# A change to a kernel

A Trainium2 kernel in Tile for eight cores. Each change is traced through the code before it is run; then its result is given, and at the end why.

## The inputs

From the reference program:

~~~python
kernel_name = 'mk_adaln_d1_jaxref_r4_a360af'
~~~

The reference program's inputs, by name, type and shape, before any split over the cores:

~~~text
L0_attn_x: bfloat16 [4, 1024, 512]
L0_attn_w_qkv: bfloat16 [1536, 512]
L0_attn_w_proj: bfloat16 [512, 512]
L0_attn_b_proj: bfloat16 [512]
L0_ffn_gate_w: bfloat16 [8, 512]
L0_ffn_router_bias: bfloat16 [8]
L0_ffn_W1: bfloat16 [8, 512, 352]
L0_ffn_W3: bfloat16 [8, 512, 352]
L0_ffn_W2: bfloat16 [8, 352, 512]
L0_ffn_sw1: bfloat16 [704, 512]
L0_ffn_sw3: bfloat16 [704, 512]
L0_ffn_sw2: bfloat16 [512, 704]
L0_c: bfloat16 [4, 512]
L0_wmod: bfloat16 [512, 3072]
~~~

## The kernel

This version passes the check below.

~~~python
from concourse import mybir
import concourse.bass as bass
from concourse.kernels.custom_comms.operand import get_peer_info
from concourse.libnrt import ArmIdentity, PhysicalAddress, TRN2_NUM_CORES_PER_NODE, logical_to_physical_core_id
ACT = mybir.ActivationFunctionType
ALU = mybir.AluOpType
ET = mybir.EngineType
BF = mybir.dt.bfloat16
F32 = mybir.dt.float32
F32R = mybir.dt.float32r
U32 = mybir.dt.uint32
def input_shard_spec():
    return {
        "L0_attn_x": (("core_a", "core_b"), "hbm", None),
        "L0_c": (("core_a", "core_b"), None),
    }
def bass_arm(k):
    return ArmIdentity(k, n=TRN2_NUM_CORES_PER_NODE)
def root_of(arm):
    return PhysicalAddress.from_phys(logical_to_physical_core_id(arm.logical - arm.logical % 8, arm.node_id_4), node_id=arm.node_id_4)
def kernel(tc, ins, outs):
    nc = tc.nc
    out = outs[0][:, :, :].rearrange("b n c -> (b n) c")
    x_in = ins["L0_attn_x"][0]
    GROUPS = [list(range(8))]
    with (
        tc.sbuf_pool(name="wp", bufs=1) as wp,
        tc.sbuf_pool(name="act", bufs=1) as ap,
        tc.psum_pool(name="ps", bufs=1) as ps,
        tc.manual_schedule(engines={ET.PE, ET.Pool, ET.DVE, ET.Activation}),
    ):
        def mm(shape=(128, 512), dt=F32):
            return ps.tile(list(shape), dt, name="mm", tag="mm", bufs=4)
        def tp(shape, dt):
            return ps.tile(list(shape), dt, name="tp", tag="tp", bufs=2)
        def sm(shape):
            return ps.tile(list(shape), F32, name="sm", tag="sm", bufs=2)
        x = ap.tile([128, 4, 512], BF, name="x", tag="x")
        nc.sync.dma_start(out=x[:], in_=x_in.rearrange("(t p) c -> p t c", p=128))
        cc = ap.tile([128, 4], BF, name="cc")
        nc.scalar.dma_start(out=cc[:], in_=ins["L0_c"][0].rearrange("(k p) -> p k", p=128), allow_slow_non_contiguous=True)
        wq_n = ap.tile([128, 12, 512], BF, name="wq_n", tag="t24")
        wmod = ap.tile([128, 4, 3072], BF, name="wmod", tag="wmod")
        wpj_n = ap.tile([128, 4, 512], BF, name="wpj_n", tag="wpj_n")
        wq_v = ins["L0_attn_w_qkv"][:, :].rearrange("(o p) c -> p o c", p=128)
        wmod_v = ins["L0_wmod"][:, :].rearrange("(k p) n -> p k n", p=128)
        nc.sync.dma_start(out=wq_n[:, 4:8], in_=wq_v[:, 4:8])
        nc.scalar.dma_start(out=wmod[:, :, 0:1024], in_=wmod_v[:, :, 0:1024])
        nc.sync.dma_start(out=wq_n[:, 8:12], in_=wq_v[:, 8:12])
        nc.scalar.dma_start(out=wq_n[:, 0:4], in_=wq_v[:, 0:4])
        nc.sync.dma_start(out=wpj_n[:], in_=ins["L0_attn_w_proj"][:, :].rearrange("(o p) c -> p o c", p=128))
        bp1 = ap.tile([1, 512], BF, name="bp1")
        nc.sync.dma_start(out=bp1[:], in_=ins["L0_attn_b_proj"][:].rearrange("(o c) -> o c", o=1))
        nc.sync.dma_start(out=wmod[:, :, 1024:1536], in_=wmod_v[:, :, 1024:1536])
        rbB = ap.tile([128, 8], BF, name="rbB")
        nc.sync.dma_start(out=rbB[:], in_=ins["L0_ffn_router_bias"][:].partition_broadcast(128))
        gw_n = ap.tile([8, 512], BF, name="gw_n")
        nc.sync.dma_start(out=gw_n[:], in_=ins["L0_ffn_gate_w"][:, :])
        nc.sync.dma_start(out=wmod[:, :, 1536:3072], in_=wmod_v[:, :, 1536:3072])
        sw2_n = ap.tile([128, 4, 704], BF, name="sw2_n", tag="hs")
        nc.sync.dma_start(out=sw2_n[:], in_=ins["L0_ffn_sw2"][:, :].rearrange("(o p) c -> p o c", p=128))
        idf = wp.tile([128, 128], F32, name="idf")
        nc.gpsimd.memset(idf[:], 0.0)
        nc.gpsimd.affine_select(out=idf[:], in_=idf[:], compare_op=ALU.not_equal, fill=1.0, base=0,
                                pattern=[[-1, 128]], channel_multiplier=1)
        idb = wp.tile([128, 128], BF, name="idb")
        nc.gpsimd.tensor_copy(idb[:], idf[:])
        iota8 = wp.tile([128, 8], F32, name="iota8")
        nc.gpsimd.iota(iota8[:], pattern=[[1, 8]], base=0, channel_multiplier=0, allow_small_or_imprecise_dtypes=True)
        oneb = wp.tile([128, 128], BF, name="oneb")
        nc.gpsimd.memset(oneb[:], 1.0)
        ltri = wp.tile([128, 128], BF, name="ltri")
        nc.gpsimd.affine_select(out=ltri[:], in_=oneb[:], compare_op=ALU.is_gt, fill=0.0, base=0,
                                pattern=[[1, 128]], channel_multiplier=-1)
        one8 = wp.tile([128, 8], F32, name="one8")
        nc.gpsimd.memset(one8[:], 1.0)
        mhalf = wp.tile([128, 1], F32, name="mhalf")
        nc.gpsimd.memset(mhalf[:], -0.5)
        warm = ap.tile([128, 1], F32, name="warm")
        nc.scalar.activation(warm[:], mhalf[:], ACT.Silu)
        zsc = ap.tile([128, 4, 1536], BF, name="zsc")
        cs = ap.tile([128, 4], F32, name="cs")
        nc.scalar.activation(cs[:], cc[:], ACT.Silu)
        def ln_stats(src, name):
            st = ap.tile([128, 4, 6], F32, name=name + "st")
            mv = ap.tile([128, 4, 2], F32, name=name + "mv")
            rs = ap.tile([128, 4], F32, name=name + "rs")
            nm = ap.tile([128, 4], F32, name=name + "nm")
            return st, mv, rs, nm
        def ln_a(src, bufs, t):
            st, mv, rs, nm = bufs
            nc.vector.bn_stats(st[:, t, :], src)
            nc.vector.bn_aggr(mv[:, t, :], st[:, t, :])
            nc.vector.tensor_scalar_add(mv[:, t, 1:2], mv[:, t, 1:2], 1e-5)
            nc.gpsimd.tensor_tensor(rs[:, t:t + 1], mv[:, t, 1:2], mhalf[:], ALU.pow)
        def ln_b(src, dst, bufs, t):
            st, mv, rs, nm = bufs
            nc.vector.scalar_tensor_tensor(nm[:, t:t + 1], mv[:, t, 0:1], -1.0, rs[:, t:t + 1], ALU.mult, ALU.mult)
            nc.scalar.activation(dst[:, t, :], src, ACT.Identity, bias=nm[:, t:t + 1], scale=rs[:, t:t + 1])
        z1 = ap.tile([128, 4, 512], F32, name="z1", tag="z")
        b1 = ln_stats(x, "l1")
        st1, mv1, rs1, nm1 = b1
        for t in range(4):
            nc.vector.bn_stats(st1[:, t, :], x[:, t, :])
            nc.vector.bn_aggr(mv1[:, t, :], st1[:, t, :])
        nc.vector.tensor_scalar_add(mv1[:, :, 1], mv1[:, :, 1], 1e-5)
        nc.gpsimd.tensor_tensor(rs1[:], mv1[:, :, 1], mhalf[:].to_broadcast([128, 4]), ALU.pow)
        nc.gpsimd.memset(zsc[:, :, 1024:1536], 0.0)
        def keep_warm(n, pf=None):
            pf = mm() if pf is None else pf
            for _ in range(n):
                nc.tensor.matmul(pf[:, 0:128], oneb[:], idb[:], start=True, stop=True)
        wqT = ap.tile([128, 4, 1536], F32R, name="wqT", tag="wqT")
        flip = [0]
        def evac(dst, src):
            flip[0] ^= 1
            if flip[0]:
                nc.vector.tensor_copy(dst, src)
            else:
                nc.scalar.copy(dst, src)
        def trans_w(nat, nblk, dst, tail=None):
            sizes = [128] * nblk
            if tail:
                sizes[-1] = tail
            for k in range(4):
                for b0 in range(0, nblk, 8):
                    bl = list(range(b0, min(b0 + 8, nblk)))
                    pt = tp([128, 1024], BF)
                    n = 0
                    for b in bl:
                        s = sizes[b]
                        nc.tensor.transpose(pt[:, n:n + s], nat[0:s, b, k * 128:(k + 1) * 128], idb[0:s, 0:s])
                        n += s
                    nc.scalar.copy(dst[:, k, b0 * 128:b0 * 128 + n], pt[:, 0:n])
        def trans_q(j):
            for k in range(4):
                pt = mm((128, 512), BF)
                for o in range(4):
                    nc.tensor.transpose(pt[:, o * 128:(o + 1) * 128], wq_n[:, 4 * j + o, k * 128:(k + 1) * 128], idb[:])
                evac(wqT[:, k, j * 512:(j + 1) * 512], pt[:])
        keep_warm(24)
        trans_q(1)
        keep_warm(12)
        chl = ap.tile([128, 4, 2], BF, name="chl")
        nc.vector.tensor_copy(chl[:, :, 0], cs[:])
        nc.vector.tensor_tensor(chl[:, :, 1], cs[:], chl[:, :, 0], ALU.subtract)
        nc.vector.scalar_tensor_tensor(nm1[:], mv1[:, :, 0], -1.0, rs1[:], ALU.mult, ALU.mult)
        for t in range(4):
            if t % 2:
                nc.vector.tensor_scalar(z1[:, t, :], x[:, t, :], rs1[:, t:t + 1], nm1[:, t:t + 1], ALU.mult, ALU.add)
            else:
                nc.scalar.activation(z1[:, t, :], x[:, t, :], ACT.Identity, bias=nm1[:, t:t + 1], scale=rs1[:, t:t + 1])
        modc = ap.tile([128, 5, 4], F32, name="modc")
        pms = ap.tile([128, 5, 4, 2], F32, name="pms")
        def mods_mm(lo, hi, cp):
            pm = sm([128, 5, 4, 2])
            for i in range(lo, hi):
                j = (0, 1, 3, 4, 5)[i]
                for m in range(4):
                    for k in range(4):
                        nc.tensor.matmul(pm[:, i, m, :], wmod[:, k, j * 512 + m * 128:j * 512 + (m + 1) * 128],
                                         chl[:, k, :], start=k == 0, stop=k == 3)
            cp(pms[:, lo:hi], pm[:, lo:hi])
        def mods_fin(lo, hi):
            nc.vector.tensor_tensor(modc[:, lo:hi], pms[:, lo:hi, :, 0], pms[:, lo:hi, :, 1], ALU.add)
            for i in (1, 3):
                if lo <= i < hi:
                    nc.vector.tensor_scalar_add(modc[:, i, :], modc[:, i, :], 1.0)
        mods_mm(0, 2, nc.vector.tensor_copy)
        mods_fin(0, 2)
        hT = ap.tile([128, 4, 512], F32R, name="hT", tag="tC")
        for k in range(4):
            pt = mm()
            for t in range(4):
                nc.tensor.transpose(pt[:, t * 128:(t + 1) * 128], z1[:, t, k * 128:(k + 1) * 128], idf[:])
            if k % 2:
                nc.vector.tensor_scalar(hT[:, k, :], pt[:], modc[:, 1, k:k + 1], modc[:, 0, k:k + 1], ALU.mult, ALU.add)
            else:
                nc.scalar.activation(hT[:, k, :], pt[:], ACT.Identity, bias=modc[:, 0, k:k + 1], scale=modc[:, 1, k:k + 1])
        trans_q(2)
        self_f = ap.tile([48, 4, 4, 32], F32, name="self_f", tag="w2k", bufs=2)
        nc.gpsimd.memset(self_f[:], 0.0)
        for b0 in (0, 32):
            nc.gpsimd.affine_select(out=self_f[:], in_=self_f[:], compare_op=ALU.not_equal, fill=1.0, base=-b0,
                                    pattern=[[-4, 4], [-1, 4], [0, 32]], channel_multiplier=1)
        selr = wp.tile([48, 4, 128], F32R, name="selr")
        nc.vector.tensor_copy(selr[:], self_f[:].rearrange("r c h i -> r c (h i)"))
        rdr = ap.tile([48, 512], F32R, name="rdr", tag="rdr")
        nc.vector.memset(rdr[:].bitcast(F32), 0.0)
        crep = ap.tile([128, 4, 2, 128], BF, name="crep", tag="c2k")
        nc.vector.tensor_copy(crep[:], chl[:].unsqueeze(3).to_broadcast([128, 4, 2, 128]))
        ks = ap.tile([128, 4, 512], F32R, name="ks", tag="tA")
        ksa = ap.tile([128, 512], F32, name="ksa", tag="w2k", bufs=2)
        ksr = ap.tile([128, 512], F32R, name="ksr", tag="w2k", bufs=2)
        vs = ap.tile([128, 4, 512], F32R, name="vs", tag="tB")
        for t in range(4):
            pk = mm()
            for k in range(4):
                nc.tensor.matmul(pk[:], hT[:, k, t * 128:(t + 1) * 128], wqT[:, k, 512:1024], start=k == 0, stop=k == 3)
            nc.vector.tensor_relu(ks[:, t, :], pk[:])
            if t:
                nc.gpsimd.tensor_tensor(ksr[:] if t == 3 else ksa[:], ksa[:] if t > 1 else ks[:, 0, :], ks[:, t, :], ALU.add)
            pv = mm()
            for k in range(4):
                nc.tensor.matmul(pv[:], hT[:, k, t * 128:(t + 1) * 128], wqT[:, k, 1024:1536], start=k == 0, stop=k == 3)
            nc.scalar.copy(vs[:, t, :], pv[:])
        onesr = ap.tile([128, 128], F32R, name="onesr")
        nc.vector.tensor_copy(onesr[:], oneb[:])
        pay = ap.tile([128, 4, 34], F32, name="pay")
        pvk = mm()
        pks = sm([128, 4, 2])
        for c in range(4):
            cs_ = slice(c * 128, (c + 1) * 128)
            for t in range(4):
                nc.tensor.matmul(pvk[:, cs_], vs[:, t, cs_], ks[:, t, cs_], start=t == 0, stop=t == 3)
        for c in range(4):
            nc.tensor.matmul(pks[:, c, :], ksr[:, c * 128:(c + 1) * 128], onesr[:, 0:2], start=True, stop=True)
        pvk4 = pvk[:].rearrange("p (c q) -> p c q", c=4)
        for h in range(4):
            r = slice(32 * h, 32 * h + 32)
            nc.vector.tensor_copy(pay[r, :, 0:32], pvk4[r, :, r])
        nc.vector.tensor_copy(pay[:, :, 32:34], pks[:])
        every = ap.tile([128, 8, 136], F32, name="every", tag="every")
        with tc.collective(replica_groups=GROUPS, shared_outs=[every[:]], sems=1) as cl:
            (rs_,) = cl.sems
            inc = cl.remote_dma_broadcast_einops(every[:], pay[:].rearrange("p c f -> p (c f)"), remote_sem=rs_, repeat="R p f -> S p R f")
            cl.wait_inc(rs_, inc, acquire=[every[:]])
        BDf = ap.tile([128, 4, 128], F32, name="BDf", tag="tA")
        nc.gpsimd.memset(BDf[:], 0.0)
        KSf = ap.tile([128, 64], F32, name="KSf")
        nc.gpsimd.memset(KSf[:], 0.0)
        pg = mm()
        n = 0
        for k in range(4):
            for s in range(2):
                nc.tensor.matmul(pg[:], crep[:, k, s, :], wmod[:, k, 1024:1536], start=n == 0, stop=n == 7)
                n += 1
        gg = wp.tile([128, 512], F32, name="gg")
        mag = ap.tile([128, 512], F32, name="mag", tag="w2k", bufs=2)
        sg = ap.tile([128, 512], F32, name="sg", tag="w2k", bufs=2)
        nc.scalar.copy(gg[:], pg[:])
        nc.vector.tensor_scalar(mag[:], gg[:], 0.25, 0.25, ALU.max, ALU.subtract)
        nc.vector.tensor_scalar(sg[:], gg[:], 0.0, 0.5, ALU.is_ge, ALU.mult)
        nc.vector.tensor_scalar(gg[:], gg[:], -0.25, None, ALU.min)
        nc.gpsimd.tensor_tensor(mag[:], mag[:], sg[:], ALU.add)
        nc.gpsimd.tensor_tensor(gg[:], gg[:], mag[:], ALU.add)
        trans_q(0)
        mods_mm(2, 5, nc.scalar.copy)
        BD = ap.tile([128, 4, 128], F32R, name="BD", tag="c2k")
        KS = ap.tile([128, 64], F32R, name="KS")
        ev = every[:].rearrange("p r (c f) -> p r c f", c=4)
        tot = ap.tile([128, 4, 34], F32, name="tot")
        both = ap.tile([128, 2, 136], F32, name="both")
        pid = nc.vector.partition_id()
        pb = nc.vector.snap((pid // 2) * 2, min_val=0, max_val=6)
        nc.vector.tensor_copy(both[:], every[:, bass.ds(pb, 2), :])
        nc.vector.tensor_tensor(tot[:].rearrange("p c f -> p (c f)"), both[:, 0, :], both[:, 1, :], ALU.add)
        for h in range(4):
            r = slice(32 * h, 32 * h + 32)
            nc.vector.tensor_copy(BDf[r, :, r], tot[r, :, 0:32])
            nc.vector.tensor_copy(KSf[r, h:64:20], tot[r, :, 32])
        nc.vector.tensor_copy(KS[:], KSf[:])
        nc.vector.tensor_copy(BD[:], BDf[:])
        qT = ap.tile([128, 4, 512], F32R, name="qT", tag="tD")
        for o in range(4):
            pq = mm()
            for k in range(4):
                nc.tensor.matmul(pq[:], wqT[:, k, o * 128:(o + 1) * 128], hT[:, k, :], start=k == 0, stop=k == 3)
            nc.scalar.activation(qT[:, o, :], pq[:], ACT.Relu)
        wpT = ap.tile([128, 4, 512], F32R, name="wpT", tag="z")
        trans_w(wpj_n, 4, wpT)
        x2 = ap.tile([128, 4, 512], F32, name="x2", tag="tC")
        gab = ap.tile([1, 512], F32R, name="gab", tag="w2k", bufs=2)
        nc.gpsimd.tensor_tensor(gab[:], gg[0:1, :], bp1[:], ALU.mult)
        gT = wp.tile([128, 4, 8], BF, name="gT")
        pgt = tp([128, 32], BF)
        for k in range(4):
            nc.tensor.transpose(pgt[:, k * 8:(k + 1) * 8], gw_n[:, k * 128:(k + 1) * 128], idb[0:8, 0:8])
        nc.vector.tensor_copy(gT[:], pgt[:].rearrange("p (k e) -> p k e", k=4))
        s13 = ap.tile([128, 2, 4, 704], BF, name="s13", tag="s13")
        s1T, s3T = s13[:, 0], s13[:, 1]
        swn = ap.tile([128, 12, 512], BF, name="swn", tag="t24")
        for i, nme in enumerate(("sw1", "sw3")):
            src = ins["L0_ffn_" + nme]
            nc.sync.dma_start(out=swn[:, 6 * i:6 * i + 5, :], in_=src[0:640, :].rearrange("(o p) c -> p o c", p=128))
            nc.sync.dma_start(out=swn[0:64, 6 * i + 5, :], in_=src[640:704, :])
        s2T = wp.tile([128, 6, 512], BF, name="s2T")
        def sw_group(g, cp):
            pt = ps.tile([128, 704], BF, name="sm", tag="sm", bufs=2)
            if g < 8:
                for b in range(6):
                    n = 128 if b < 5 else 64
                    nc.tensor.transpose(pt[:, b * 128:b * 128 + n], swn[0:n, 6 * (g // 4) + b, (g % 4) * 128:(g % 4 + 1) * 128], idb[0:n, 0:n])
                cp(s13[:, g // 4, g % 4, :], pt[:])
            else:
                f = g - 8
                w = 128 if f < 5 else 64
                for o in range(4):
                    nc.tensor.transpose(pt[0:w, o * 128:(o + 1) * 128], sw2_n[:, o, f * 128:f * 128 + w], idb[:])
                cp(s2T[0:w, f, :], pt[0:w, 0:512])
        W1f = ap.tile([128, 8 * 1408 + 32], BF, name="W1f", tag="wmod")
        W1 = W1f[:, 0:8 * 1408].rearrange("p (e k h) -> p e k h", e=8, k=4)
        W3f = wp.tile([128, 8 * 1408 + 32], BF, name="W3f")
        W3 = W3f[:, 0:8 * 1408].rearrange("p (e k h) -> p e k h", e=8, k=4)
        W2 = ap.tile([128, 8, 3, 512], BF, name="W2", tag="wqT")
        for e in range(8):
            nc.sync.dma_start(out=W1[:, e], in_=ins["L0_ffn_W1"][e].rearrange("(k p) h -> p k h", p=128))
            nc.sync.dma_start(out=W3[:, e], in_=ins["L0_ffn_W3"][e].rearrange("(k p) h -> p k h", p=128))
            nc.sync.dma_start(out=W2[:, e, 0:2, :], in_=ins["L0_ffn_W2"][e, 0:256, :].rearrange("(k p) h -> p k h", p=128))
            nc.sync.dma_start(out=W2[0:96, e, 2, :], in_=ins["L0_ffn_W2"][e, 256:352, :])
        nc.gpsimd.memset(W2[96:128, :, 2, :], 0.0)
        pdt = sm([16, 512])
        for c in range(4):
            nc.tensor.matmul(pdt[:], KS[:, c * 16:(c + 1) * 16], qT[:, c, :], start=c == 0, stop=c == 3)
        dts = ap.tile([16, 512], F32, name="dts", tag="w2k", bufs=2)
        nc.scalar.copy(dts[:], pdt[:])
        M = ap.tile([128, 4, 512], F32R, name="M", tag="tA")
        pMs = []
        for c in range(4):
            pM = mm()
            nc.tensor.matmul(pM[:], BD[:, c, :], wpT[:, c, :], start=True, stop=True)
            pMs.append(pM)
        pden = sm([128, 4, 16])
        for t in range(4):
            nc.tensor.transpose(pden[:, t, :], dts[:, t * 128:(t + 1) * 128], idf[0:16, 0:16])
        rden = ap.tile([128, 4, 16], F32, name="rden")
        nc.vector.tensor_scalar_add(rden[:], pden[:], 1e-15)
        nc.vector.reciprocal(rden[:], rden[:])
        mtmp = ap.tile([128, 2, 512], F32, name="mtmp", tag="hl")
        for c in (2, 3):
            nc.scalar.copy(mtmp[:, c - 2, :], pMs[c][:])
            nc.gpsimd.tensor_tensor(M[:, c, :], mtmp[:, c - 2, :], gg[:], ALU.mult)
        for c in (0, 1):
            nc.vector.tensor_tensor(M[:, c, :], pMs[c][:], gg[:], ALU.mult)
        sw_group(0, nc.scalar.copy)
        prd = tp([16, 512], F32)
        for t in range(4):
            nc.tensor.transpose(prd[:, t * 128:(t + 1) * 128], rden[:, t, :], idf[:])
        nc.scalar.copy(rdr[0:16, :], prd[:])
        nc.vector.tensor_tensor(rdr[32:48, :], prd[:], rdr[0:16, :], ALU.subtract)
        sw_group(1, nc.scalar.copy)
        sw_group(2, nc.scalar.copy)
        sw_group(3, nc.scalar.copy)
        qn = ap.tile([128, 4, 512], F32R, name="qn", tag="tB")
        for c in range(4):
            pB = mm()
            nc.tensor.matmul(pB[:], selr[:, c, :], rdr[:], start=True, stop=True)
            if c:
                nc.vector.tensor_tensor(qn[:, c, :], pB[:], qT[:, c, :], ALU.mult)
            else:
                qtmp = ap.tile([128, 512], F32, name="qtmp", tag="w2k", bufs=2)
                nc.scalar.copy(qtmp[:], pB[:])
                nc.gpsimd.tensor_tensor(qn[:, c, :], qtmp[:], qT[:, c, :], ALU.mult)
        for g in (4, 5):
            sw_group(g, nc.scalar.copy)
        mods_fin(2, 5)
        gbc = wp.tile([128, 4], F32, name="gbc")
        gbt = ap.tile([128, 2, 4], F32, name="gbt")
        nc.vector.tensor_scalar(gbt[:, 0, :], modc[:, 4, :], -1.0, 0.25, ALU.mult, ALU.max)
        nc.vector.tensor_tensor(gbt[:, 0, :], modc[:, 4, :], gbt[:, 0, :], ALU.max)
        nc.vector.tensor_scalar(gbt[:, 1, :], modc[:, 4, :], 0.0, 2.0, ALU.is_ge, ALU.mult)
        nc.vector.scalar_tensor_tensor(gbc[:], gbt[:, 1, :], 1.0, gbt[:, 0, :], ALU.subtract, ALU.mult)
        for o in range(4):
            nc.scalar.activation(sw2_n[:, o, :], sw2_n[:, o, :], ACT.Copy, scale=gbc[:, o:o + 1])
        z2 = ap.tile([128, 4, 512], F32, name="z2", tag="z")
        b2 = ln_stats(x2, "l2")
        z2b = ap.tile([128, 4, 512], BF, name="z2b", tag="every")
        hh = ap.tile([128, 4, 512], BF, name="hh")
        hl = ap.tile([128, 4, 512], BF, name="hl", tag="hl")
        pas = []
        plg = sm([128, 4, 8])
        def attn(t):
            pa = mm()
            pas.append(pa)
            nc.tensor.matmul(pa[:], idb[:], x[:, t, :], start=True, stop=False)
            nc.tensor.matmul(pa[:], onesr[0:1, :], gab[:], start=False, stop=False)
            for c in (1, 2, 3, 0):
                nc.tensor.matmul(pa[:], qn[:, c, t * 128:(t + 1) * 128], M[:, c, :], start=False, stop=c == 0)
            ln_a(pa[:], b2, t)
        def transposed(t):
            pt = tp([128, 4, 128], F32) if t != 2 else sm([128, 4, 128])
            for k in range(4):
                nc.tensor.transpose(pt[:, k, :], z2[:, t, k * 128:(k + 1) * 128], idf[:])
            hm = ap.tile([128, 4, 128], F32, name="hm", tag="c2k" if t == 2 else "w2k", bufs=1 if t == 2 else 2)
            ts = slice(t * 128, (t + 1) * 128)
            for k in range(4):
                if t == 2:
                    nc.vector.tensor_scalar(hm[:, k, :], pt[:, k, :], modc[:, 3, k:k + 1], modc[:, 2, k:k + 1], ALU.mult, ALU.add)
                else:
                    nc.scalar.activation(hm[:, k, :], pt[:, k, :], ACT.Identity, bias=modc[:, 2, k:k + 1], scale=modc[:, 3, k:k + 1])
            eng = nc.vector if t > 1 else nc.gpsimd
            eng.tensor_copy(hh[:, :, ts], hm[:])
            eng.tensor_tensor(hl[:, :, ts], hm[:], hh[:, :, ts], ALU.subtract)
        def logits(t):
            n = 0
            for src in (hh, hl):
                for k in range(4):
                    nc.tensor.matmul(plg[:, t, :], src[:, k, t * 128:(t + 1) * 128], gT[:, k, :], start=n == 0, stop=n == 7)
                    n += 1
        def norm(t):
            nc.vector.tensor_scalar(z2[:, t, :], pas[t][:], b2[1][:, t, 0:1], b2[2][:, t:t + 1], ALU.subtract, ALU.mult)
        iota_s = ap.tile([128, 1024], mybir.dt.float16, name="iota_s", tag="rdr")
        nc.gpsimd.iota(iota_s[:], pattern=[[1, 1024]], base=0, channel_multiplier=0, allow_small_or_imprecise_dtypes=True)
        attn(0)
        attn(1)
        norm(0)
        attn(2)
        norm(1)
        nc.scalar.copy(x2[:, 0, :], pas[0][:])
        attn(3)
        norm(2)
        norm(3)
        nc.scalar.copy(x2[:, 1, :], pas[1][:])
        transposed(0)
        transposed(1)
        pf_ = mm()
        keep_warm(8, pf_)
        transposed(2)
        keep_warm(7, pf_)
        transposed(3)
        logits(0)
        keep_warm(20, pf_)
        sw_group(6, nc.scalar.copy)
        sw_group(7, nc.scalar.copy)
        nc.scalar.copy(x2[:, 2, :], pas[2][:])
        for t in (1, 2, 3):
            logits(t)
        nc.gpsimd.memset(W1f[:, 8 * 1408:], 0.0)
        nc.gpsimd.memset(W3f[:, 8 * 1408:], 0.0)
        sc = ap.tile([128, 4, 8], F32, name="sc")
        nc.scalar.activation(sc[:], plg[:], ACT.Tanh, scale=0.5)
        for t in range(4):
            nc.gpsimd.tensor_copy(z2b[:, t, :], z2[:, t, :])
        nc.scalar.copy(x2[:, 3, :], pas[3][:])
        for g in (8, 9, 10):
            sw_group(g, nc.scalar.copy)
        nc.vector.tensor_scalar(sc[:], sc[:], 0.5, 0.5, ALU.mult, ALU.add)
        sel = ap.tile([128, 4, 8], F32, name="sel")
        nc.vector.tensor_tensor(sel[:], sc[:], rbB[:].unsqueeze(1).to_broadcast([128, 4, 8]), ALU.add)
        mx = ap.tile([128, 4, 8], F32, name="mx")
        mi = ap.tile([128, 4, 8], U32, name="mi")
        for t in range(4):
            nc.vector.max(mx[:, t, :], sel[:, t, :])
            nc.vector.max_index(mi[:, t, :], mx[:, t, :], sel[:, t, :])
        mif = ap.tile([128, 4, 2], F32, name="mif")
        nc.vector.tensor_copy(mif[:], mi[:, :, 0:2])
        io = iota8[:].unsqueeze(1).to_broadcast([128, 4, 8])
        M12 = ap.tile([128, 2, 4, 8], F32, name="M12")
        for j in range(2):
            nc.vector.tensor_tensor(M12[:, j], io, mif[:, :, j:j + 1].to_broadcast([128, 4, 8]), ALU.is_equal)
        maskb = ap.tile([128, 4, 8], BF, name="maskb")
        nc.vector.tensor_tensor(maskb[:], M12[:, 0], M12[:, 1], ALU.add)
        keep_warm(14, pf_)
        prk = sm([128, 5, 8])
        for t in range(4):
            for j in range(t):
                nc.tensor.matmul(prk[:, t, :], oneb[:], maskb[:, j, :], start=j == 0, stop=False)
            nc.tensor.matmul(prk[:, t, :], ltri[:], maskb[:, t, :], start=t == 0, stop=True)
        for t in range(4):
            nc.tensor.matmul(prk[:, 4, :], oneb[:], maskb[:, t, :], start=t == 0, stop=t == 3)
        for g in (11, 12, 13):
            sw_group(g, nc.scalar.copy)
        hs = ap.tile([128, 6, 512], BF, name="hs", tag="hs")
        def glu(dst, w, lh1, lh3, eng):
            pa_, pb_ = mm(), mm()
            for k in range(4):
                nc.tensor.matmul(pa_[0:w, :], lh1(k), hh[:, k, :], start=k == 0, stop=k == 3)
            for k in range(4):
                nc.tensor.matmul(pb_[0:w, :], lh3(k), hh[:, k, :], start=k == 0, stop=k == 3)
            sl_ = ap.tile([128, 512], BF, name="sl_", bufs=2)
            nc.scalar.activation(sl_[0:w, :], pa_[0:w, :], ACT.Silu)
            if eng is nc.gpsimd:
                sb_ = ap.tile([128, 512], BF, name="sb_", tag="w2k", bufs=2)
                nc.scalar.copy(sb_[0:w, :], pb_[0:w, :])
                eng.tensor_tensor(dst, sb_[0:w, :], sl_[0:w, :], ALU.mult)
            else:
                eng.tensor_tensor(dst, pb_[0:w, :], sl_[0:w, :], ALU.mult)
        def shared_up(f):
            w = 128 if f < 5 else 64
            glu(hs[0:w, f, :], w, lambda k: s1T[:, k, f * 128:f * 128 + w], lambda k: s3T[:, k, f * 128:f * 128 + w],
                nc.gpsimd if f < 2 else nc.vector)
        shared_up(0)
        rk = ap.tile([128, 5, 8], F32, name="rk")
        nc.vector.tensor_copy(rk[:], prk[:])
        cum = ap.tile([128, 8], F32, name="cum")
        nc.vector.tensor_tensor_scan(cum[:], one8[:], rk[:, 4, :], 0.0, ALU.mult, ALU.add)
        nc.vector.tensor_tensor(cum[:], cum[:], rk[:, 4, :], ALU.subtract)
        cnt = ap.tile([1, 2, 8], mybir.dt.int32, name="cnt")
        nc.vector.tensor_scalar_max(cnt[:, 0, :], rk[0:1, 4, :], 1.0)
        nc.vector.tensor_copy(cnt[:, 1, :], cum[0:1, :])
        pe_ = ap.tile([128, 4, 8], F32, name="pe_")
        nc.vector.tensor_tensor(pe_[:], rk[:, 0:4, :], cum[:].unsqueeze(1).to_broadcast([128, 4, 8]), ALU.add)
        t12 = ap.tile([128, 2, 4, 8], F32, name="t12")
        nc.vector.tensor_tensor(t12[:], M12[:], pe_[:].unsqueeze(1).to_broadcast([128, 2, 4, 8]), ALU.mult)
        posf = ap.tile([128, 2, 4], F32, name="posf")
        nc.vector.tensor_reduce(posf[:], t12[:], mybir.AxisListType.X, ALU.add)
        oh = [ap.tile([128, 4, 1024], BF, name=f"oh{j}", tag=("tA", "tB")[j]) for j in range(2)]
        ohs = ap.tile([128, 4, 1024], BF, name="ohs", tag="z")
        with tc.high_priority():
            for t in range(4):
                for j in range(2):
                    nc.vector.tensor_scalar(oh[j][:, t, :], iota_s[:], posf[:, j, t:t + 1], None, ALU.is_equal)
                (nc.vector if t % 2 else nc.gpsimd).tensor_tensor(ohs[:, t, :], oh[0][:, t, :], oh[1][:, t, :], ALU.add)
        gt = ap.tile([128, 2, 4], F32, name="gt")
        nc.vector.tensor_tensor(t12[:], M12[:], sc[:].unsqueeze(1).to_broadcast([128, 2, 4, 8]), ALU.mult)
        nc.vector.tensor_reduce(gt[:], t12[:], mybir.AxisListType.X, ALU.add)
        gs = ap.tile([128, 4], F32, name="gs")
        nc.vector.tensor_tensor(gs[:], gt[:, 0, :], gt[:, 1, :], ALU.add)
        nc.vector.tensor_scalar_max(gs[:], gs[:], 1e-12)
        nc.vector.reciprocal(gs[:], gs[:])
        gtb = ap.tile([128, 2, 4], F32, name="gtb")
        nc.vector.tensor_tensor(gtb[:], gt[:], gs[:].unsqueeze(1).to_broadcast([128, 2, 4]), ALU.mult)
        def gated(t):
            nc.vector.tensor_scalar(oh[0][:, t, :], oh[0][:, t, :], gtb[:, 0, t:t + 1], None, ALU.mult)
            nc.vector.scalar_tensor_tensor(oh[1][:, t, :], oh[1][:, t, :], gtb[:, 1, t:t + 1], oh[0][:, t, :], ALU.mult, ALU.add)
        pe_sh = []
        def load_extent(eng, e):
            c = eng.value_load(cnt[0:1, 0, e:e + 1], min_val=1, max_val=512)
            reg = eng.shape_register(e)
            eng.move_shape([reg], [[(1, c)]])
            return reg
        act_sh, dst_ = [], [0]
        shared_up(1)
        for e in range(3):
            act_sh.append(load_extent(nc.scalar, e))
        glt = ap.tile([128, 6, 3, 512], BF, name="glt", tag="t24")
        nc.gpsimd.memset(glt[:, 0:4], 0.0)
        gated(0)
        for hf in range(2):
            pts = [mm() for _ in range(4)]
            for e in range(4 * hf, 4 * hf + 4):
                pe_sh.append(load_extent(nc.tensor, e))
            for t in range(4):
                for k in range(4):
                    nc.tensor.matmul(pts[k][:], z2b[:, t, k * 128:(k + 1) * 128],
                                     ohs[:, t, hf * 512:(hf + 1) * 512], start=t == 0, stop=t == 3)
            for k in range(4):
                dst = zsc[:, k, hf * 512:(hf + 1) * 512]
                if k % 2:
                    nc.vector.tensor_scalar(dst, pts[k][:], modc[:, 3, k:k + 1], modc[:, 2, k:k + 1], ALU.mult, ALU.add)
                else:
                    nc.scalar.activation(dst, pts[k][:], ACT.Identity, bias=modc[:, 2, k:k + 1], scale=modc[:, 3, k:k + 1])
            if hf == 0:
                gated(1)
                gated(2)
        yE = ap.tile([128, 2, 4, 512], BF, name="yE", tag="tD")
        nc.gpsimd.memset(yE[:], 0.0)
        ysc = ap.tile([128, 4, 1536], BF, name="ysc", tag="s13")
        wins = [ap.tile([128, 4, 512], BF, name="win0", tag="x"), ap.tile([128, 4, 512], BF, name="win1", tag="wpj_n")]
        gst = [nc.gpsimd.value_load(cnt[0:1, 1, e:e + 1], min_val=0, max_val=1024) for e in range(6)]
        if True:
            def window(e):
                nc.vector.tensor_copy(wins[e % 2][:], zsc[:, :, bass.ds(dst_[e], 512)])
            def mult(e, f=slice(0, 3)):
                nc.vector.tensor_tensor(glt[:, 4 + e % 2, f], glt[:, e % 2, f], glt[:, 2 + e % 2, f], ALU.mult)
            def up(e):
                win = wins[e % 2] if e else zsc
                for f in range(3):
                    w = 128 if f < 2 else 96
                    pa_, pb_ = mm(), mm()
                    for p_, Wf in ((pa_, W1f), (pb_, W3f)):
                        for k in range(4):
                            o = e * 1408 + k * 352 + f * 128
                            nc.tensor.matmul(p_[:].shape_from_register(pe_sh[e]), Wf[:, o:o + 128],
                                             win[:, k, 0:512].shape_from_register(pe_sh[e]), start=k == 0, stop=k == 3)
                    nc.scalar.activation(glt[0:w, e % 2, f, :].shape_from_register(act_sh[e]),
                                         pa_[0:w, :].shape_from_register(act_sh[e]), ACT.Silu)
                    nc.scalar.activation(glt[0:w, 2 + e % 2, f, :].shape_from_register(act_sh[e]),
                                         pb_[0:w, :].shape_from_register(act_sh[e]), ACT.Copy)
                    if e == 7:
                        mult(7, slice(f, f + 1))
            def down(e):
                for d in range(4):
                    py = tp([128, 512], F32) if d < 2 else sm([128, 512])
                    for f in range(3):
                        nc.tensor.matmul(py[:].shape_from_register(pe_sh[e]), W2[:, e, f, d * 128:(d + 1) * 128],
                                         glt[:, 4 + e % 2, f, :].shape_from_register(pe_sh[e]), start=f == 0, stop=f == 2)
                    nc.scalar.activation(yE[:, e % 2, d, :].shape_from_register(act_sh[e]),
                                         py[:].shape_from_register(act_sh[e]), ACT.Copy, scale=gbc[:, d:d + 1])
                    if e == 7:
                        nc.vector.tensor_copy(ysc[:, d, bass.ds(dst_[e], 512)], yE[:, e % 2, d])
                if e < 6:
                    nc.gpsimd.tensor_copy(ysc[:, :, bass.ds(gst[e], 512)], yE[:, e % 2])
                elif e == 6:
                    nc.vector.tensor_copy(ysc[:, :, bass.ds(dst_[e], 512)], yE[:, e % 2])
            def shared_down(t):
                pd = mm()
                for f in range(6):
                    w = 128 if f < 5 else 64
                    nc.tensor.matmul(pd[:], hs[0:w, f, t * 128:(t + 1) * 128], s2T[0:w, f, :], start=f == 0, stop=f == 5)
                nc.vector.tensor_tensor(x2[:, t, :], pd[:], x2[:, t, :], ALU.add)
            def oh_block(e):
                pt = mm((128, 512), BF)
                for t in range(4):
                    nc.tensor.transpose(pt[:, t * 128:(t + 1) * 128], oh[1][:, t, e * 128:(e + 1) * 128], idb[:])
                nc.vector.tensor_copy(ohT[:, e, :], pt[:])
            def extents(e):
                act_sh.append(load_extent(nc.scalar, e))
                dst_.append(nc.vector.value_load(cnt[0:1, 1, e:e + 1], min_val=0, max_val=1024))
            dst_.append(nc.vector.value_load(cnt[0:1, 1, 1:2], min_val=0, max_val=1024))
            window(1)
            dst_.append(nc.vector.value_load(cnt[0:1, 1, 2:3], min_val=0, max_val=1024))
            up(0)
            mult(0)
            window(2)
            gated(3)
            shared_up(2)
            shared_up(3)
            extents(3)
            up(1)
            shared_up(4)
            shared_up(5)
            ohT = ap.tile([128, 8, 512], BF, name="ohT", tag="tA")
            extents(4)
            down(0)
            for e in range(2, 8):
                if e < 7:
                    up(e)
                    if e + 3 < 8:
                        extents(e + 3)
                    mult(e - 1)
                    window(e + 1)
                else:
                    mult(6)
                    up(7)
                down(e - 1)
                oh_block(e - 2)
                if e > 2 and e < 7:
                    shared_down(e - 3)
            down(7)
            oh_block(6)
            oh_block(7)
        yrow = ap.tile([128, 8, 512], BF, name="yrow", tag="tB")
        def y_rows(i):
            pt = ps.tile([128, 512], BF, name="yt", tag=("tp", "tp", "sm", "sm", "mm", "mm", "tp", "sm")[i], bufs=(2, 2, 2, 2, 4, 4, 2, 2)[i])
            for d in range(4):
                nc.tensor.transpose(pt[:, d * 128:(d + 1) * 128], ysc[:, d, i * 128:(i + 1) * 128], idb[:])
            if i % 5 in (0, 2, 4):
                nc.vector.tensor_copy(yrow[:, i, :], pt[:])
            else:
                nc.scalar.copy(yrow[:, i, :], pt[:])
        pts = [mm()]
        def combine(t, i):
            nc.tensor.matmul(pts[t][:], ohT[:, i, t * 128:(t + 1) * 128], yrow[:, i, :], start=i == 0, stop=i == 7)
        for i in range(4):
            y_rows(i)
        for i in range(8):
            if i < 4:
                y_rows(i + 4)
            combine(0, i)
        y = ap.tile([128, 4, 512], BF, name="y", tag="hl")
        ov = out.rearrange("(r t p) c -> t p r c", r=8, t=4)
        fin = [ap.tile([128, 2, 8, 512], BF, name=f"fin{t}", tag=("wmod", "wqT")[t]) for t in range(2)]
        peers = {}
        for k in range(TRN2_NUM_CORES_PER_NODE):
            me = bass_arm(k)
            peers[k] = (me.logical % 8, get_peer_info(me.pa, root_of(me)))
        with tc.collective(replica_groups=GROUPS, shared_outs=[fin[0][:], fin[1][:]], sems=8) as cl:
            for t in range(4):
                if t:
                    pts.append(mm())
                    for i in range(8):
                        combine(t, i)
                nc.vector.tensor_tensor(y[:, t, :], pts[t][:], x2[:, t, :], ALU.add)
            cl.wait_entry_barrier(synchronizes=[fin[0][:], fin[1][:]])
            for arm in tc.SwitchCoreId([ET.Pool, ET.SP, ET.Activation], n=TRN2_NUM_CORES_PER_NODE):
                rank, _ = peers[int(arm)]
                base = arm.logical - rank
                if rank:
                    _, peer = peers[int(arm)]
                    for t in range(4):
                        cl.remote_dma(fin[t // 2][:, t % 2, rank], y[:, t, :], remote_sem=cl.sems[2 * t + rank // 4],
                                      pid=peer.peer_pid, routing_id=peer.peer_routing_id, dma_engine_mask=peer.peer_dma_mask)
                else:
                    tot = [0, 0]
                    for k, (r, i) in peers.items():
                        if r and bass_arm(k).logical - r == base:
                            tot[r // 4] += i.peer_dma_mask.bit_count()
                    for t in range(4):
                        (nc.sync, nc.scalar)[t % 2].dma_start(out=ov[t][:, 0], in_=y[:, t, :])
                        for g, q in enumerate((nc.sync, nc.scalar)):
                            r = slice(max(1, 4 * g), 4 * g + 4)
                            cl.wait_inc(cl.sems[2 * t + g], tot[g], acquire=[fin[t // 2][:, t % 2, r]])
                            q.dma_start(out=ov[t][:, r], in_=fin[t // 2][:, t % 2, r])
~~~

## The check

Each version is built for the chip and then run in the instruction-level simulator with its race detector on. The run must end, and the outputs must be finite and agree with the reference within bounds. A version can fail by a data race, a semaphore race, a deadlock, NaN or inf, wrong values, a read of memory that it has not written, or a refusal by the build. The simulator fills memory that was never written with NaN and refuses most reads of bytes that still belong to an earlier tile. Tile gives a tile its slot at its first write; tiles of one tag take their slots in the order in which the code first writes them, while other ready work may be reordered; a deadlock over slots is found when the kernel is built. The race detector takes semaphore waits and drains, with what follows from them, as order. Queue order serves between TensorE's matmuls and transposes, except in the row-tile case below; on another engine it does not order a compute instruction's write after an earlier compute instruction's read, whatever the distance. It also counts as data races, when nothing orders them, two engines on one PSUM bank and 32-partition quadrant, reads included; two matmuls from different row tiles of one tiling mode into one bank and quadrant; and two Pool instructions in which different Q7 cores both read or both write the same 16 partitions, the cores being counted from each operand's start partition. A wait on an engine's compute instruction covers its earlier compute instructions. Most reads of SBUF or PSUM bytes last written under another tensor's name are refused, padding included.

## Change 1, to the kernel above

~~~diff
--- before.py
+++ after.py
@@ -432,8 +432,32 @@
         for t in range(4):
             nc.gpsimd.tensor_copy(z2b[:, t, :], z2[:, t, :])
         nc.scalar.copy(x2[:, 3, :], pas[3][:])
-        for g in (8, 9, 10):
-            sw_group(g, nc.scalar.copy)
+        glt = ap.tile([128, 6, 3, 512], BF, name="glt", tag="t24")
+        nc.gpsimd.memset(glt[:, 0:4], 0.0)
+        hs03 = ap.tile([128, 4, 512], BF, name="hs03", tag="hl")
+        hs_ = [hs03[:, 0], hs03[:, 1], hs03[:, 2], hs03[:, 3]]
+        def glu(dst, w, lh1, lh3, eng):
+            pa_, pb_ = mm(), mm()
+            for k in range(4):
+                nc.tensor.matmul(pa_[0:w, :], lh1(k), hh[:, k, :], start=k == 0, stop=k == 3)
+            for k in range(4):
+                nc.tensor.matmul(pb_[0:w, :], lh3(k), hh[:, k, :], start=k == 0, stop=k == 3)
+            sl_ = ap.tile([128, 512], BF, name="sl_", bufs=2)
+            nc.scalar.activation(sl_[0:w, :], pa_[0:w, :], ACT.Silu)
+            if eng is nc.gpsimd:
+                sb_ = ap.tile([128, 512], BF, name="sb_", tag="w2k", bufs=2)
+                nc.scalar.copy(sb_[0:w, :], pb_[0:w, :])
+                eng.tensor_tensor(dst, sb_[0:w, :], sl_[0:w, :], ALU.mult)
+            else:
+                eng.tensor_tensor(dst, pb_[0:w, :], sl_[0:w, :], ALU.mult)
+        def shared_up(f):
+            if f == 4:
+                hs45 = ap.tile([128, 2, 512], BF, name="hs45", tag="hs")
+                hs_.extend([hs45[:, 0], hs45[:, 1]])
+            w = 128 if f < 5 else 64
+            glu(hs_[f][0:w, :], w, lambda k: s1T[:, k, f * 128:f * 128 + w], lambda k: s3T[:, k, f * 128:f * 128 + w],
+                nc.gpsimd if f < 4 else nc.vector)
+        shared_up(0)
         nc.vector.tensor_scalar(sc[:], sc[:], 0.5, 0.5, ALU.mult, ALU.add)
         sel = ap.tile([128, 4, 8], F32, name="sel")
         nc.vector.tensor_tensor(sel[:], sc[:], rbB[:].unsqueeze(1).to_broadcast([128, 4, 8]), ALU.add)
@@ -450,7 +474,6 @@
             nc.vector.tensor_tensor(M12[:, j], io, mif[:, :, j:j + 1].to_broadcast([128, 4, 8]), ALU.is_equal)
         maskb = ap.tile([128, 4, 8], BF, name="maskb")
         nc.vector.tensor_tensor(maskb[:], M12[:, 0], M12[:, 1], ALU.add)
-        keep_warm(14, pf_)
         prk = sm([128, 5, 8])
         for t in range(4):
             for j in range(t):
@@ -458,28 +481,15 @@
             nc.tensor.matmul(prk[:, t, :], ltri[:], maskb[:, t, :], start=t == 0, stop=True)
         for t in range(4):
             nc.tensor.matmul(prk[:, 4, :], oneb[:], maskb[:, t, :], start=t == 0, stop=t == 3)
+        shared_up(1)
+        yE = ap.tile([128, 2, 4, 512], BF, name="yE", tag="tD")
+        nc.gpsimd.memset(yE[:], 0.0)
+        for g in (8, 9, 10):
+            sw_group(g, nc.scalar.copy)
+        shared_up(2)
         for g in (11, 12, 13):
             sw_group(g, nc.scalar.copy)
-        hs = ap.tile([128, 6, 512], BF, name="hs", tag="hs")
-        def glu(dst, w, lh1, lh3, eng):
-            pa_, pb_ = mm(), mm()
-            for k in range(4):
-                nc.tensor.matmul(pa_[0:w, :], lh1(k), hh[:, k, :], start=k == 0, stop=k == 3)
-            for k in range(4):
-                nc.tensor.matmul(pb_[0:w, :], lh3(k), hh[:, k, :], start=k == 0, stop=k == 3)
-            sl_ = ap.tile([128, 512], BF, name="sl_", bufs=2)
-            nc.scalar.activation(sl_[0:w, :], pa_[0:w, :], ACT.Silu)
-            if eng is nc.gpsimd:
-                sb_ = ap.tile([128, 512], BF, name="sb_", tag="w2k", bufs=2)
-                nc.scalar.copy(sb_[0:w, :], pb_[0:w, :])
-                eng.tensor_tensor(dst, sb_[0:w, :], sl_[0:w, :], ALU.mult)
-            else:
-                eng.tensor_tensor(dst, pb_[0:w, :], sl_[0:w, :], ALU.mult)
-        def shared_up(f):
-            w = 128 if f < 5 else 64
-            glu(hs[0:w, f, :], w, lambda k: s1T[:, k, f * 128:f * 128 + w], lambda k: s3T[:, k, f * 128:f * 128 + w],
-                nc.gpsimd if f < 2 else nc.vector)
-        shared_up(0)
+        shared_up(3)
         rk = ap.tile([128, 5, 8], F32, name="rk")
         nc.vector.tensor_copy(rk[:], prk[:])
         cum = ap.tile([128, 8], F32, name="cum")
@@ -500,7 +510,7 @@
             for t in range(4):
                 for j in range(2):
                     nc.vector.tensor_scalar(oh[j][:, t, :], iota_s[:], posf[:, j, t:t + 1], None, ALU.is_equal)
-                (nc.vector if t % 2 else nc.gpsimd).tensor_tensor(ohs[:, t, :], oh[0][:, t, :], oh[1][:, t, :], ALU.add)
+                nc.vector.tensor_tensor(ohs[:, t, :], oh[0][:, t, :], oh[1][:, t, :], ALU.add)
         gt = ap.tile([128, 2, 4], F32, name="gt")
         nc.vector.tensor_tensor(t12[:], M12[:], sc[:].unsqueeze(1).to_broadcast([128, 2, 4, 8]), ALU.mult)
         nc.vector.tensor_reduce(gt[:], t12[:], mybir.AxisListType.X, ALU.add)
@@ -520,11 +530,8 @@
             eng.move_shape([reg], [[(1, c)]])
             return reg
         act_sh, dst_ = [], [0]
-        shared_up(1)
         for e in range(3):
             act_sh.append(load_extent(nc.scalar, e))
-        glt = ap.tile([128, 6, 3, 512], BF, name="glt", tag="t24")
-        nc.gpsimd.memset(glt[:, 0:4], 0.0)
         gated(0)
         for hf in range(2):
             pts = [mm() for _ in range(4)]
@@ -543,8 +550,6 @@
             if hf == 0:
                 gated(1)
                 gated(2)
-        yE = ap.tile([128, 2, 4, 512], BF, name="yE", tag="tD")
-        nc.gpsimd.memset(yE[:], 0.0)
         ysc = ap.tile([128, 4, 1536], BF, name="ysc", tag="s13")
         wins = [ap.tile([128, 4, 512], BF, name="win0", tag="x"), ap.tile([128, 4, 512], BF, name="win1", tag="wpj_n")]
         gst = [nc.gpsimd.value_load(cnt[0:1, 1, e:e + 1], min_val=0, max_val=1024) for e in range(6)]
@@ -587,7 +592,7 @@
                 pd = mm()
                 for f in range(6):
                     w = 128 if f < 5 else 64
-                    nc.tensor.matmul(pd[:], hs[0:w, f, t * 128:(t + 1) * 128], s2T[0:w, f, :], start=f == 0, stop=f == 5)
+                    nc.tensor.matmul(pd[:], hs_[f][0:w, t * 128:(t + 1) * 128], s2T[0:w, f, :], start=f == 0, stop=f == 5)
                 nc.vector.tensor_tensor(x2[:, t, :], pd[:], x2[:, t, :], ALU.add)
             def oh_block(e):
                 pt = mm((128, 512), BF)
@@ -604,11 +609,9 @@
             mult(0)
             window(2)
             gated(3)
-            shared_up(2)
-            shared_up(3)
+            shared_up(4)
             extents(3)
             up(1)
-            shared_up(4)
             shared_up(5)
             ohT = ap.tile([128, 8, 512], BF, name="ohT", tag="tA")
             extents(4)
@@ -648,7 +651,7 @@
             if i < 4:
                 y_rows(i + 4)
             combine(0, i)
-        y = ap.tile([128, 4, 512], BF, name="y", tag="hl")
+        y = ap.tile([128, 4, 512], BF, name="y", tag="x")
         ov = out.rearrange("(r t p) c -> t p r c", r=8, t=4)
         fin = [ap.tile([128, 2, 8, 512], BF, name=f"fin{t}", tag=("wmod", "wqT")[t]) for t in range(2)]
         peers = {}
~~~

### Trace

1. The diff, hunk by hunk.
 - Hunk 1: `sw_group(8..10)` leaves the spot after `x2[:, 3, :]`. In its place come `glt` (tag t24) with its Pool memset, `hs03` (tag hl), the list `hs_`, `glu`, `shared_up` (which makes `hs45`, tag hs, at f == 4) and `shared_up(0)`.
 - Hunk 2: `keep_warm(14, pf_)` goes.
 - Hunk 3: after the `prk` matmuls come `shared_up(1)`, `yE` (tag tD) with its memset, groups 8 to 10, `shared_up(2)`, groups 11 to 13 and `shared_up(3)`. The old `hs` tile goes.
 - Hunk 4: all four `ohs` adds run on DVE.
 - Hunks 5 and 6: the old places of `shared_up(1)`, `glt` and `yE` are emptied.
 - Hunk 7: `shared_down` reads `hs_[f][0:w, ...]`.
 - Hunk 8: only `shared_up(4)` and `shared_up(5)` remain after `up(0)`.
 - Hunk 9: `y` moves from tag hl to tag x.

2. Tag t24 holds wq_n, swn, glt. Does the earlier `nc.gpsimd.memset(glt[:, 0:4], 0.0)` overrun readers of swn? Only `sw_group(g)` with g < 8 reads swn. Groups 0 to 5 stand before `attn`; `sw_group(6, ...)` and `sw_group(7, ...)` stand before `logits(1)`. Groups 8 to 13 read `sw2_n`. The release therefore depends only on PE work written earlier. That PE work waits for DVE and ACT work which needs nothing that Pool does after the memset. No cycle arises.

3. Tag hl holds mtmp, hl, hs03. Reads of `hl` come from `logits(0)` to `logits(3)`, all above the new lines. hs03 is first written by Pool's `eng.tensor_tensor(dst, sb_..., sl_...)` in `shared_up(0)`, behind the PE release of hl. It is 4*512*2 = 4096 bytes, as hl is. Its last read is `shared_down(3)` at e = 6. The old successor `y` has left the tag, so nothing waits behind it.

4. Tag hs holds sw2_n, hs45. With f = 4 the first write is DVE's product after `up(0)`. sw2_n's last reader is `sw_group(13)`, before `shared_up(3)`. The slot size becomes 4*704*2 = 5632 bytes instead of 6144, so space does not grow.

5. Is each `hs_` entry written before its read, in shape? f = 0: `hs03[:, 0]`, w = 128, written whole. f = 3: `hs03[:, 3]`. f = 5: `hs45[:, 1][0:64, :]`, and `shared_down` reads `hs_[5][0:64, ...]`, so the unwritten partitions 64 to 127 stay unread. `hs_.extend` runs when `shared_up(4)` is called, giving indices 4 and 5 before any `shared_down`. The first `shared_down(0)` is at e = 3, after all six.

6. Inputs of the moved `shared_up(0)`: `s1T` and `s3T` are s13, filled by groups 0 to 7, all issued and evacuated by ACT copies above. `hh` for t = 0..3 is written in `transposed(0..3)`. Both have their writers. s13's successor `ysc` is first written in `down(0)`, still after `shared_up(5)`.

7. The sm tag has two buffers. Formerly the order was 8, 9, 10, prk, 11, 12, 13; now prk is followed by six group tiles, and prk is read only by `nc.vector.tensor_copy(rk[:], prk[:])` after `shared_up(3)`. Can a group needing prk's slot wait for ever? Suppose slots rotate: sw8 takes the other slot and sw9 needs prk's. Its release is the `rk` copy on DVE. What precedes that copy on DVE is `maskb`, `M12` and so on; the products of `shared_up(0..3)` are on Pool (`f < 4`), so DVE has nothing between `maskb` and `rk` that waits for sw9. The copy needs only prk's matmuls, which PE issues before sw8. If a free slot is taken instead, sw8's slot is freed by its ACT copy. Both ways progress.

8. Had f = 2 or 3 stayed on DVE, DVE would have held their products ahead of `rk`, a possible circle only if slots rotate; `nc.gpsimd if f < 4` removes that.

9. The mm tag has four buffers. At `shared_up(0)` the holders are pas[1], pas[2], pas[3] and pf_ at most. pas[1..3] end with `norm` on DVE and ACT copies to x2, the last being `x2[:, 3, :]`, above `shared_up(0)` on ACT. Without `keep_warm(14)`, pf_ ends at `keep_warm(20, pf_)`, and it has no reader. pa_ and pb_ of each later call are drained by ACT's Silu and copy, in code order.

10. sl_ (2 buffers) and sb_ (w2k, 2 buffers): `shared_up(2)` on ACT needs Pool's product 0 done. Pool's queue is z2b copies, glt memset, product 0, product 1, yE memset, product 2, product 3. None waits for a later ACT or PE item: product 1 needs only sb_1 and sl_1, already ahead in ACT. hm(1) and hm(3) in w2k end with Pool and DVE work placed earlier.

11. yE on tag tD follows qT. qT is read by the `pdt` matmuls and by the `qn` products, all before `attn`. The memset follows freely, and `yE` is written by ACT and read by Pool and DVE only in `down`.

12. `ohs` on DVE: `oh[0]` and `oh[1]` are written by DVE just before. The Trainium skill's VectorE page warns that its pipeline drain does not make a same-engine read-after-write safe; the dependency is between named tiles, which the framework tracks and synchronises, and t = 1 and 3 already took that path on this engine. `gated(0)` later overwrites `oh[0]` under the same tracking. Tag z: ohs follows z2, whose readers are Pool's z2b copies and PE transposes, both earlier. Operands all start at partition 0 in SBUF, so the quadrant hazard does not arise.

13. Pool operands: `sb_`, `sl_` and hs03 are SBUF; `pb_` reaches Pool only through `nc.scalar.copy`. The skill's PSUM page bars GpSimd from PSUM, and no such operand appears. All start at partition 0, so core shares line up.

14. `y` on tag x follows x and win0. `x` ends with `attn(3)`. win0 is written by `window(2)`, `window(4)`, `window(6)`, and last read by `up(6)`. `y` is first written after `combine(0, 7)`, later than that. It is 4096 bytes like win0, and its DMA reads end the kernel. `fin` keeps its tags.

15. Values: blocks 2 and 3 now round `pb_` to bf16 before the product, as blocks 0 and 1 already did; the effect is one more bf16 rounding on part of the shared branch. It is small against a bf16 `hs`.

16. Weighing: no step leaves an open fault. The riskiest new access is the group tiles in the sm tag behind a live prk; it closes by the group's ACT copy if a free slot is taken, and if slots rotate by `nc.gpsimd if f < 4`, which leaves the `rk` copy on DVE free to run. The next is hs03 over hl, closed by the last `logits(t)`. The forecast is a pass, with a slot cycle the residual worry.

Verdict before the run: it passes the check (chance of passing: 85 in 100).

### Result

The version passed the check.

## Why change 1 passed

A near version deadlocked:

~~~text
concourse.bass_interp.DeadlockException: Deadlock detected!
Tile hs_963 (needed by I-978, InstTensorTensor from kernel.py::449) is waiting for a slot of tag 'hs' (without tag= or offset=, a tile's tag is its name) of pool 'act' (bufs=1); all of that tag's slots are held by sw2_n_125.
Tile sl__1059 (needed by I-1060, InstActivation from kernel.py::445) is waiting for a slot of tag 'sl_' (without tag= or offset=, a tile's tag is its name) of pool 'act' (bufs=2); all of that tag's slots are held by sl__1024, sl__974.
[cut]
~~~

From that version to this one:

~~~diff
--- before.py
+++ after.py
@@ -435,5 +435,6 @@
         glt = ap.tile([128, 6, 3, 512], BF, name="glt", tag="t24")
         nc.gpsimd.memset(glt[:, 0:4], 0.0)
-        hs = ap.tile([128, 6, 512], BF, name="hs")
+        hs03 = ap.tile([128, 4, 512], BF, name="hs03", tag="hl")
+        hs_ = [hs03[:, 0], hs03[:, 1], hs03[:, 2], hs03[:, 3]]
         def glu(dst, w, lh1, lh3, eng):
             pa_, pb_ = mm(), mm()
@@ -451,6 +452,9 @@
                 eng.tensor_tensor(dst, pb_[0:w, :], sl_[0:w, :], ALU.mult)
         def shared_up(f):
+            if f == 4:
+                hs45 = ap.tile([128, 2, 512], BF, name="hs45", tag="hs")
+                hs_.extend([hs45[:, 0], hs45[:, 1]])
             w = 128 if f < 5 else 64
-            glu(hs[0:w, f, :], w, lambda k: s1T[:, k, f * 128:f * 128 + w], lambda k: s3T[:, k, f * 128:f * 128 + w],
+            glu(hs_[f][0:w, :], w, lambda k: s1T[:, k, f * 128:f * 128 + w], lambda k: s3T[:, k, f * 128:f * 128 + w],
                 nc.gpsimd if f < 4 else nc.vector)
         shared_up(0)
@@ -589,5 +593,5 @@
                 for f in range(6):
                     w = 128 if f < 5 else 64
-                    nc.tensor.matmul(pd[:], hs[0:w, f, t * 128:(t + 1) * 128], s2T[0:w, f, :], start=f == 0, stop=f == 5)
+                    nc.tensor.matmul(pd[:], hs_[f][0:w, t * 128:(t + 1) * 128], s2T[0:w, f, :], start=f == 0, stop=f == 5)
                 nc.vector.tensor_tensor(x2[:, t, :], pd[:], x2[:, t, :], ALU.add)
             def oh_block(e):
@@ -648,5 +652,5 @@
                 y_rows(i + 4)
             combine(0, i)
-        y = ap.tile([128, 4, 512], BF, name="y", tag="hl")
+        y = ap.tile([128, 4, 512], BF, name="y", tag="x")
         ov = out.rearrange("(r t p) c -> t p r c", r=8, t=4)
         fin = [ap.tile([128, 2, 8, 512], BF, name=f"fin{t}", tag=("wmod", "wqT")[t]) for t in range(2)]
~~~

The easiest place to break was the early `shared_up(0)` against tag "hs", which `sw2_n` holds until the last of groups 8 to 13 has transposed it.

In the near version, `hs = ap.tile([128, 6, 512], BF, name="hs")` had no tag. By the message's rule, a tile's tag is then its name, so it shared the single slot of 'hs' with `sw2_n`. Its first write, I-978, is likely block 0's product. That write waits for group 13. With two `sm` slots, group 13 cannot transpose before group 11's copy frees one, and groups 11 to 13 are evacuated by `nc.scalar.copy` behind block 2's Silu, likely I-1060. That Silu waits for an `sl_` slot, and both are held by tiles likely of blocks 0 and 1, whose products cannot run. The message is cut, so these pairings are inferred.

The passing version breaks the circle with `tag="hl"` on `hs03`. `hl` was last read by `logits(t)`, above the new code, so product 0 frees `sl_`. `hs45` keeps tag "hs", but it is made at `if f == 4:`, first written after `up(0)`, below group 13. In the original kernel, `hs` shared the tag safely because groups 11 to 13 preceded `shared_up(0)`.

On a chip. No chip run of this version is shown, and a pass in the simulator leaves that open.

The trace in hindsight. The forecast was right. Steps 3 and 4 decided it: hs03 waits only for `logits(0)` to `logits(3)`, and hs45 is first written after `sw_group(13)`. Step 9 is false in one clause: in `shared_up(4)` and `shared_up(5)` `pb_` is drained by DVE's product, not by an ACT copy, which did not change the outcome. Step 16 ranks the sm tag as riskiest, while the near version broke on tag 'hs', which step 4 closes in a line without tracing what an earlier first write would do. Step 10 names the `sl_` dependence that appears in the message. The pass settles the residual worry over a slot cycle, including groups 8 to 13 behind a live `prk`. The circle in step 8, with blocks 2 and 3 left on DVE, is not run. Several closings lean on the framework's dependency tracking rather than on a printed line.

To carry over. When work is moved ahead of other work in a kernel with single-slot tags, check for each tile it first writes whether the slot's previous tile still has readers further down, and whether those readers queue behind the moved work; a tile without a tag takes its name as its tag.
